# First-trip setup of the conv2 tap-sum weights: an earlier S23 split with its own semaphore, renumbered waits, and a later wait for x

A Trainium2 kernel in raw Bass, reviewed for correctness before it was run.

## The reference

~~~python
import numpy as np
import jax
import jax.numpy as jnp
def _softmax(x, axis=-1):
    return jax.nn.softmax(x, axis=axis)
def _gelu(x):
    return jax.nn.gelu(x, approximate=True)
def _silu(x):
    return jax.nn.silu(x)
def _sigmoid(x):
    return jax.nn.sigmoid(x)
def _layernorm(x, axis=-1, eps=1e-05):
    m = jnp.mean(x, axis=axis, keepdims=True)
    v = jnp.var(x, axis=axis, keepdims=True)
    return (x - m) / jnp.sqrt(v + eps)
def _scatter_add(tgt, idx, src, axis=0):
    return tgt.at[idx].add(src)
def _segment_sum(src, seg, n):
    return jax.ops.segment_sum(src, seg, n)
kernel_name = 'mk_adj_resnorm_d1_adj_r2_d3861d'
def setup_inputs(seed: int=0):
    np.random.seed(seed)
    _w = jnp.asarray
    def _rec_inputs():
        import jax
        import jax.numpy as jnp
        _gk = jax.random.key(seed)
        x = 7.22e-05 + 1 * jax.random.normal(jax.random.fold_in(_gk, 1), (32, 256, 128), jnp.float32)
        _w = (1.0 + jnp.arange(256, dtype=jnp.float32)) ** (-0.5)
        _w = _w / _w.mean()
        _pij = jnp.clip(0.015625 * _w[:, None] * _w[None, :], 0.0, 1.0)
        _a = jax.random.uniform(jax.random.fold_in(_gk, 2), (32, 256, 256)) < _pij
        _a = jnp.logical_or(_a, jnp.swapaxes(_a, -1, -2))
        _a = jnp.logical_or(_a, jnp.eye(256, dtype=bool))
        _af = _a.astype(jnp.float32)
        adj = _af
        return (x, adj)
    x, adj = _rec_inputs()
    def _L0_gnn_setup():
        import jax, jax.numpy as jnp
        import numpy as np
        from jax import lax
        DIM = 128
        EPS = 1e-05
        def _bn(h, g, b, m, v):
            scale = g / jnp.sqrt(v + EPS)
            return h * scale[None, :, None] + (b - m * scale)[None, :, None]
        def _conv1d(h, w, pad):
            return lax.conv_general_dilated(h, w, window_strides=(1,), padding=[(pad, pad)], dimension_numbers=('NCH', 'OIH', 'NCH'))
        key = jax.random.key(seed)
        ks = jax.random.split(key, 16)
        bs, n, d = (16, 1024, DIM)
        s = 0.05
        return {'x': jax.random.normal(ks[0], (bs, n, d), jnp.float32), 'mask': jnp.ones((bs, n, n), jnp.float32), 'w_se': jax.random.normal(ks[1], (3, d), jnp.float32) * s, 'b_se': jnp.zeros((3,), jnp.float32), 'conv1_w': jax.random.normal(ks[2], (d, d, 1), jnp.float32) * s, 'bn1_g': jnp.ones((d,), jnp.float32), 'bn1_b': jnp.zeros((d,), jnp.float32), 'bn1_m': jnp.zeros((d,), jnp.float32), 'bn1_v': jnp.ones((d,), jnp.float32), 'conv2_w': jax.random.normal(ks[3], (d, d, 17), jnp.float32) * s, 'bn2_g': jnp.ones((d,), jnp.float32), 'bn2_b': jnp.zeros((d,), jnp.float32), 'bn2_m': jnp.zeros((d,), jnp.float32), 'bn2_v': jnp.ones((d,), jnp.float32), 'w_msg': jax.random.normal(ks[4], (d, d), jnp.float32) * s, 'b_msg': jnp.zeros((d,), jnp.float32), 'w_ih': jax.random.normal(ks[5], (3 * d, 2 * d), jnp.float32) * s, 'b_ih': jnp.zeros((3 * d,), jnp.float32), 'w_hh': jax.random.normal(ks[6], (3 * d, d), jnp.float32) * s, 'b_hh': jnp.zeros((3 * d,), jnp.float32)}
    _L0_gnn_all = _L0_gnn_setup()
    _L0_gnn_in = {k: v for k, v in _L0_gnn_all.items() if k in ('w_se', 'b_se', 'conv1_w', 'bn1_g', 'bn1_b', 'bn1_m', 'bn1_v', 'conv2_w', 'bn2_g', 'bn2_b', 'bn2_m', 'bn2_v', 'w_msg', 'b_msg', 'w_ih', 'b_ih', 'w_hh', 'b_hh')}
    del _L0_gnn_all
    return {'x': x, 'adj': adj, 'L0_gnn_w_se': _L0_gnn_in['w_se'], 'L0_gnn_b_se': _L0_gnn_in['b_se'], 'L0_gnn_conv1_w': _L0_gnn_in['conv1_w'], 'L0_gnn_bn1_g': _L0_gnn_in['bn1_g'], 'L0_gnn_bn1_b': _L0_gnn_in['bn1_b'], 'L0_gnn_bn1_m': _L0_gnn_in['bn1_m'], 'L0_gnn_bn1_v': _L0_gnn_in['bn1_v'], 'L0_gnn_conv2_w': _L0_gnn_in['conv2_w'], 'L0_gnn_bn2_g': _L0_gnn_in['bn2_g'], 'L0_gnn_bn2_b': _L0_gnn_in['bn2_b'], 'L0_gnn_bn2_m': _L0_gnn_in['bn2_m'], 'L0_gnn_bn2_v': _L0_gnn_in['bn2_v'], 'L0_gnn_w_msg': _L0_gnn_in['w_msg'], 'L0_gnn_b_msg': _L0_gnn_in['b_msg'], 'L0_gnn_w_ih': _L0_gnn_in['w_ih'], 'L0_gnn_b_ih': _L0_gnn_in['b_ih'], 'L0_gnn_w_hh': _L0_gnn_in['w_hh'], 'L0_gnn_b_hh': _L0_gnn_in['b_hh']}
def reference(x, adj, L0_gnn_w_se, L0_gnn_b_se, L0_gnn_conv1_w, L0_gnn_bn1_g, L0_gnn_bn1_b, L0_gnn_bn1_m, L0_gnn_bn1_v, L0_gnn_conv2_w, L0_gnn_bn2_g, L0_gnn_bn2_b, L0_gnn_bn2_m, L0_gnn_bn2_v, L0_gnn_w_msg, L0_gnn_b_msg, L0_gnn_w_ih, L0_gnn_b_ih, L0_gnn_w_hh, L0_gnn_b_hh):
    import jax
    import jax.numpy as jnp
    def _L0_gnn_ref(x, mask, w_se, b_se, conv1_w, bn1_g, bn1_b, bn1_m, bn1_v, conv2_w, bn2_g, bn2_b, bn2_m, bn2_v, w_msg, b_msg, w_ih, b_ih, w_hh, b_hh):
        import jax, jax.numpy as jnp
        import numpy as np
        from jax import lax
        DIM = 128
        EPS = 1e-05
        def _bn(h, g, b, m, v):
            scale = g / jnp.sqrt(v + EPS)
            return h * scale[None, :, None] + (b - m * scale)[None, :, None]
        def _conv1d(h, w, pad):
            return lax.conv_general_dilated(h, w, window_strides=(1,), padding=[(pad, pad)], dimension_numbers=('NCH', 'OIH', 'NCH'))
        d = x.shape[-1]
        xc = jnp.transpose(x, (0, 2, 1))
        h = _bn(_conv1d(xc, conv1_w, 0), bn1_g, bn1_b, bn1_m, bn1_v)
        h = jax.nn.relu(h)
        h = _bn(_conv1d(h, conv2_w, 8), bn2_g, bn2_b, bn2_m, bn2_v)
        x_conv = jnp.transpose(jax.nn.relu(h + xc), (0, 2, 1))
        s = x @ w_se.T + b_se
        sq = jnp.sum(s * s, axis=-1)
        dist = sq[:, :, None] + sq[:, None, :] - 2.0 * jnp.einsum('bnd,bmd->bnm', s, s)
        A = jnp.exp(-dist) * mask
        msg = jax.nn.relu(x @ w_msg.T + b_msg)
        x_nmp = jnp.einsum('bnm,bmd->bnd', A, msg)
        x_in = jnp.concatenate([x_conv, x_nmp], axis=-1)
        gi = x_in @ w_ih.T + b_ih
        gh = x @ w_hh.T + b_hh
        gi_r, gi_z, gi_n = (gi[..., :d], gi[..., d:2 * d], gi[..., 2 * d:])
        gh_r, gh_z, gh_n = (gh[..., :d], gh[..., d:2 * d], gh[..., 2 * d:])
        r = jax.nn.sigmoid(gi_r + gh_r)
        z = jax.nn.sigmoid(gi_z + gh_z)
        nn_ = jnp.tanh(gi_n + r * gh_n)
        return (1.0 - z) * nn_ + z * x
    x = _layernorm(x + _L0_gnn_ref(x, adj, L0_gnn_w_se, L0_gnn_b_se, L0_gnn_conv1_w, L0_gnn_bn1_g, L0_gnn_bn1_b, L0_gnn_bn1_m, L0_gnn_bn1_v, L0_gnn_conv2_w, L0_gnn_bn2_g, L0_gnn_bn2_b, L0_gnn_bn2_m, L0_gnn_bn2_v, L0_gnn_w_msg, L0_gnn_b_msg, L0_gnn_w_ih, L0_gnn_b_ih, L0_gnn_w_hh, L0_gnn_b_hh), axis=-1)
    return x
_drawn_inputs = setup_inputs
def setup_inputs(seed=0):
    import zlib
    import numpy as np
    out = dict(_drawn_inputs(seed))
    spreads = {'L0_gnn_b_se': (0.0, 2.0),
     'L0_gnn_bn1_g': (1.0, 0.6),
     'L0_gnn_bn1_b': (0.0, 0.462),
     'L0_gnn_bn1_m': (0.0, 0.418),
     'L0_gnn_bn1_v': (1.0, 0.6),
     'L0_gnn_bn2_g': (1.0, 0.6),
     'L0_gnn_bn2_b': (0.0, 0.7),
     'L0_gnn_bn2_m': (0.0, 0.644),
     'L0_gnn_bn2_v': (1.0, 0.6),
     'L0_gnn_b_msg': (0.0, 0.278),
     'L0_gnn_b_ih': (0.0, 0.295),
     'L0_gnn_b_hh': (0.0, 0.371)}
    factors = {}
    for name, (base, spread) in spreads.items():
        noise = np.random.default_rng([zlib.crc32(name.encode()), seed]).standard_normal(out[name].shape)
        drawn = base * np.exp(spread * noise) if base else spread * noise
        out[name] = jnp.asarray(drawn.astype(out[name].dtype))
    for name, factor in factors.items():
        out[name] = (out[name] * factor).astype(out[name].dtype)
    return out
~~~

## The kernel before

This version passed the check below.

Parts that the change does not touch are left out, as marked.

~~~python
from contextlib import ExitStack
import numpy as np
import concourse.bass as bass
from concourse import mybir
ALU = mybir.AluOpType
ACT = mybir.ActivationFunctionType
F32 = mybir.dt.float32
F32R = mybir.dt.float32r
P = 128
B = 32
N = 256
TAPS = 17
PAD = 8
EPS = 1e-5
GB = 8
NG = B // GB
C = GB * N
PH = 4
NI = N // PH
J = (N + 2 * PAD) // PH
JP = PAD // PH
CH = 512
NC = C // CH
MB = N // P
NB = CH // P
TG = TAPS // 4
SL = GB * J
QS = SL // NC
STACK = 20
D2, D3, H3, F0, F1, F2, F3, E1, E3 = range(9)
NS = 9
S01, S02, S13, S23, S0123 = range(4, 9)
NSUM = 5
PRODUCTS = [
# ... lines 35 to 38 left out
NP = len(PRODUCTS)
G1, G2, B1, B2, M1, M2, V1, V2, BIR, BIZ, BHR, BHZ, BHN, BIN = range(14)
KAL, KCL, KAR, KCR, KNL, KNR, KNM = range(14, 21)
SEL, IDN = 21, 21 + P
NCST = 21 + 2 * P
ISD1, ISD2, SC1, SC2, SH1, SH2, TM1, TM2, BR, BZ, BH, BSE, BL, BRR, NSC2 = range(15)
NVEC = 15
W1, WMSG, HHR, HHZ, HHN, ICR, ICZ, ICN, IMR, IMZ, IMN = range(11)
NW = 11
NF = 3
SM = 3 + NF * P
ZW = 224
def build(nc, xt_d, xn_d, adj_d, wsm_d, wcv_d, cst_d, bmsg_d, bse_d, selb_d, out_d):
    with ExitStack() as ctx:
        def sb(name, shape, dt=F32):
            return ctx.enter_context(nc.sbuf_tensor(name, shape, dt))
        def sem(name):
            return ctx.enter_context(nc.semaphore(name))
# ... lines 57 to 61 left out
        H = sb("H", [P, PH, SL])
        EF = sb("EF", [P, 2, 10, QS])
# ... lines 64 to 77 left out
        L, R = sb("L", [P, 2, N], F32R), sb("R", [P, 2, N], F32R)
# ... lines 79 to 84 left out
        rstd = sb("rstd", [P, C // P])
        pconst = sb("pconst", [P, 4])
        A = r
        VL, VR = z, hn
        ef = EF[:, :, :, :].rearrange("p u a b -> p (u a b)")
        P1_first = xs
        P1_later = ef[:, 2 * CH:4 * CH].rearrange("p (c n) -> p c n", c=2)
        S_later = [ef[:, (j % 2) * CH:(j % 2 + 1) * CH] for j in range(3)]
        S_first = [x[:, CH:2 * CH], ef[:, SL:SL + CH], ef[:, 0:CH]]
        E_all = ef[:, 0:4 * SL].rearrange("p (c j) -> p c j", c=4)
        F_one = ef[:, 4 * SL:5 * SL]
        w_first = hn[:, 1, 0:SM]
        w_rest = adj[:, 1, :, :, :].rearrange("p b m n -> p (b m n)")[:, 0:(NW - NF) * P]
        taps = xn
        tapsum = [x[:, i * CH:(i + 1) * CH].rearrange("p (g o) -> p g o", g=TG) for i in range(4)]
        tapsum.append(r[:, 0, :].rearrange("p (g o) -> p g o", g=TG))
        x_first = r
        bank = [ctx.enter_context(nc.psum_tensor(f"bank{i}", [P, CH], F32)) for i in range(8)]
        conv1_bank = nmp_bank = [bank[0], bank[1]]
        u_bank, dist_bank, msg_bank = [bank[2], bank[4]], [bank[3], bank[4]], bank[5]
        r_bank, z_bank, in_bank, hn_bank = bank[2], bank[3], bank[4], bank[5]
        conv2_bank = turn_bank = [bank[6], bank[7]]
        x_loaded = [sem(f"x_loaded{k}") for k in range(NC)]
        x_first_loaded = [sem(f"x_first_loaded{s}") for s in range(2)]
        xs_loaded = [sem(f"xs_loaded{s}") for s in range(2)]
        xn_loaded = [sem(f"xn_loaded{k}") for k in range(NC)]
        adj_loaded = [sem(f"adj_loaded{s}") for s in range(2)]
        out_stored = [sem(f"out_stored{k}") for k in range(NC)]
        cst_loaded, bias_loaded, taps_loaded = sem("cst_loaded"), sem("bias_loaded"), sem("taps_loaded")
        small_loaded = [sem("small_loaded0"), sem("small_loaded1")]
        pconst_ready, eps_added, pool_step = sem("pconst_ready"), sem("eps_added"), sem("pool_step")
        vec_ready, bse_spread, setup_step = sem("vec_ready"), sem("bse_spread"), sem("setup_step")
        whi_ready, small_ready, gatesw_ready = sem("whi_ready"), sem("small_ready"), sem("gatesw_ready")
        tapsum_ready, cwhi_ready, cw_ready = sem("tapsum_ready"), sem("cwhi_ready"), sem("cw_ready")
        xhi_ready, x_ready = sem("xhi_ready"), sem("x_ready")
        conv1_done, h_ready = sem("conv1_done"), sem("h_ready")
        u_done, sq_ready, usum_done = sem("u_done"), sem("sq_ready"), sem("usum_done")
        lrhi_ready, lr_ready = sem("lrhi_ready"), sem("lr_ready")
        msg_done, msg_half = sem("msg_done"), sem("msg_half")
        msg_summed, msg_ready = sem("msg_summed"), sem("msg_ready")
        dist_done, exp_ready, a_ready = sem("dist_done"), sem("exp_ready"), sem("a_ready")
        nmp_done, mhi_ready, m_ready = sem("nmp_done"), sem("mhi_ready"), sem("m_ready")
        d_ready, vahi_ready, va_ready = sem("d_ready"), sem("vahi_ready"), sem("va_ready")
        e_ready, ef_ready, vbhi_ready, vb_ready = sem("e_ready"), sem("ef_ready"), sem("vbhi_ready"), sem("vb_ready")
        slot_diff, slot_hi, slot_lo = sem("slot_diff"), sem("slot_hi"), sem("slot_lo")
        conv2_done, s_ready, prod_used = sem("conv2_done"), sem("s_ready"), sem("prod_used")
        t_step, t_ready, chi_ready, c_ready = sem("t_step"), sem("t_ready"), sem("chi_ready"), sem("c_ready")
        gx_done, rhn_done, in_done, z_done = sem("gx_done"), sem("rhn_done"), sem("in_done"), sem("z_done")
        r_ready, hn_ready, z_ready, n_ready = sem("r_ready"), sem("hn_ready"), sem("z_ready"), sem("n_ready")
        gated_ready, narg_ready, diff_ready, f_ready = (
            sem("gated_ready"), sem("narg_ready"), sem("diff_ready"), sem("f_ready"))
        turn_done, y_ready = sem("turn_done"), sem("y_ready")
        stats_ready, mv_ready, rstd_ready, out_ready = (
            sem("stats_ready"), sem("mv_ready"), sem("rstd_ready"), sem("out_ready"))
        block = ctx.enter_context(nc.Block())
        def chunk(t, k):
            return t[:, k * CH:(k + 1) * CH]
        def nodes(t, b, mb):
            return t[:, b * N + mb * P:b * N + (mb + 1) * P]
        def part(t, s, k):
            return t[:, s, k * QS:(k + 1) * QS]
        def phase(t, c):
            return t[:, :].rearrange("p (b c i) -> p c b i", b=GB, c=PH)[:, c]
        def inner(c):
            return H[:, c, :].rearrange("p (b j) -> p b j", b=GB)[:, :, JP:JP + NI]
        def grid(t):
            return t.rearrange("p (b i) -> p b i", b=GB)
        def odd_e(k):
            return EF[:, k % 2, 0:4, :].rearrange("p (a two) j -> p a two j", two=2)[:, :, 1, :]
        def f32(ap):
            return ap.bitcast(F32)
        @block.sync
        def _(sp):
            def load_x(g, k):
                sp.dma_start(chunk(x, k), xt_d[g, :, k * CH:(k + 1) * CH]).then_inc(x_loaded[k], 16)
            def load_xs(g, k):
                sp.dma_start(xs[:, k % 2], xt_d[g, :, k * CH:(k + 1) * CH]).then_inc(xs_loaded[k % 2], 16)
            def load_xn(g, k):
                sp.dma_start(xn[:, NB * k:NB * k + NB, :],
                             xn_d[g, :, NB * k:NB * k + NB, :]).then_inc(xn_loaded[k], 16)
            def load_adj(g, pair):
                sp.dma_start(adj[:, pair % 2], adj_d[g, pair]).then_inc(adj_loaded[pair % 2], 16)
            def store(g, k):
                sp.wait_ge(out_ready, 4 * g + k + 1)
                sp.dma_start(out_d[g, :, NB * k:NB * k + NB, :],
                             xn[:, NB * k:NB * k + NB, :]).then_inc(out_stored[k], 16)
            def adj_rest(g):
                for pair in range(2, 4):
                    sp.wait_ge(a_ready, 8 * g + 2 * pair - 2)
                    load_adj(g, pair)
            sp.dma_start(w_first, wsm_d[:, 0:SM]).then_inc(small_loaded[0], 16)
            load_xs(0, 0)
            sp.dma_start(cst[:, :], cst_d[:, :]).then_inc(cst_loaded, 16)
            load_xs(0, 1)
            sp.dma_start(bse[:, :], bse_d[:, :]).then_inc(bias_loaded, 16)
            sp.dma_start(selb[:, :], selb_d[:, :]).then_inc(bias_loaded, 16)
            sp.dma_start(bmsg[:, :], bmsg_d[:, :]).then_inc(bias_loaded, 16)
            for k in (2, 3):
                sp.dma_start(x_first[:, k - 2], xt_d[0, :, k * CH:(k + 1) * CH]).then_inc(x_first_loaded[k - 2], 16)
            sp.dma_start(taps[:, :, :], wcv_d[:, 0:TAPS - 1, :]).then_inc(taps_loaded, 16)
            sp.dma_start(last_tap[:, :, :], wcv_d[:, TAPS - 1:TAPS, :]).then_inc(taps_loaded, 16)
            load_adj(0, 0)
            sp.dma_start(w_rest, wsm_d[:, SM:]).then_inc(small_loaded[1], 16)
            sp.wait_ge(gatesw_ready, 1)
            load_adj(0, 1)
            sp.wait_ge(cw_ready, 7)
            for k in range(NC):
                load_x(0, k)
            adj_rest(0)
            sp.wait_ge(cw_ready, NP)
            for k in range(NC):
                load_xn(0, k)
            with sp.Fori(0, NG - 1) as g:
                sp.wait_ge(t_ready, 4)
                for s in range(2):
                    sp.wait_ge(x_ready, 4 * g + s + 3)
                    load_xs(g + 1, s)
                    sp.wait_ge(a_ready, 8 * g + 2 * s + 6)
                    load_adj(g + 1, s)
                for k in range(NC):
                    if k < 2:
                        sp.wait_ge(x_ready, 4 * g + k + 5)
                        load_xs(g + 1, k + 2)
                    sp.wait_ge(diff_ready, 4 * g + k + 1)
                    load_x(g + 1, k)
                adj_rest(g + 1)
                for k in range(NC):
                    store(g, k)
                for k in range(NC):
                    sp.wait_ge(out_stored[k], 16 * g + 16)
                    load_xn(g + 1, k)
            for k in range(NC):
                store(NG - 1, k)
            for k in range(NC):
                sp.wait_ge(out_stored[k], 16 * NG)
        @block.tensor
        def _(pe):
            def mm(out, lhs, rhs, start=False, stop=False):
                return nc.tensor.matmul(out, lhs, rhs, start=start, stop=stop, skip_group_check=True)
            def three(out, w_h, w_l, v_h, v_l, start, stop):
                mm(out, w_h, v_h, start=start)
                mm(out, w_h, v_l)
                return mm(out, w_l, v_h, stop=stop)
            def conv1(g, k):
                pe.wait_ge(x_ready, 4 * g + k + 1)
                if k >= 2:
                    pe.wait_ge(h_ready, 4 * g + k - 1)
                three(conv1_bank[k % 2][:, :], w_hi[:, W1, :], w_lo[:, W1, :], chunk(x_hi, k), chunk(x_lo, k),
                      True, True).then_inc(conv1_done, 1)
            def u_rows(g, q):
                pe.wait_ge(x_ready, 4 * g + 2 * q + 2)
                for i in range(4):
                    b = 4 * q + i
                    s = slice(96 - 32 * i, ZW - 32 * i)
# ... lines 239 to 243 left out
                mm(u_bank[q][:, 0:N], cst[:, SEL:SEL + P], VL[:, q, 0:N], stop=True).then_inc(usum_done, 1)
            def messages(g, b):
                if b >= 1:
                    pe.wait_ge(msg_summed, 8 * g + b)
                pe.wait_ge(x_ready, 4 * g + b // 2 + 1)
                rows = bmsg_r[:, :].rearrange("p (o d) -> p o d", o=1).broadcast_to([2, MB, P])
                halves = msg_bank[:, :].rearrange("p (m h d) -> p m h d", m=MB, h=2)
                for mb in range(MB):
                    mm(halves[:, mb], nodes(x_hi, b, mb), w_hl[:, :, WMSG, :], start=(mb == 0))
                    mm(halves[:, mb, 0], nodes(x_lo, b, mb), w_hi[:, WMSG, :])
                mm(halves[:, :, 0], ones_r[:, :], rows, stop=True).then_inc(msg_done, 1)
            def distances(g, b):
                q, i = b // 4, b % 4
                pe.wait_ge(lr_ready, 2 * g + q + 1)
                if b >= 2:
                    pe.wait_ge(exp_ready, 8 * g + b - 1)
                elif b == 1:
                    pe.wait_ge(lrhi_ready, 2 * g + 2)
                rows = slice(32 * i, 32 * i + STACK)
                for mb in range(MB):
                    last = mm(dist_bank[b % 2][:, mb * N:(mb + 1) * N], L[rows, q, mb * P:(mb + 1) * P],
                              R[rows, q, :], start=True, stop=True)
                last.then_inc(dist_done, 1)
            def gather(g, b):
                pair = b // 2
                pe.wait_ge(msg_ready, 8 * g + b + 1)
                pe.wait_ge(a_ready, 8 * g + b + 1)
                if b % 2 == 0:
                    if pair < 2:
                        pe.wait_ge(h_ready, 4 * g + pair + 3)
                    else:
                        pe.wait_ge(m_ready, 4 * g + pair - 1)
                for mb in range(MB):
                    last = mm(nmp_bank[pair % 2][:, (b % 2) * N:(b % 2 + 1) * N], msg[:, b % 2, mb, :],
                              A[:, b % 2, mb * N:(mb + 1) * N], start=(mb == 0), stop=(mb == MB - 1))
                last.then_inc(nmp_done, 1)
            def conv2(g, n, first):
                slot, f, extra = PRODUCTS[n]
                if n == 0:
                    pe.wait_ge(va_ready, 4 * g + 4)
                if first and n >= 3:
                    pe.wait_ge(slot_lo, n - 2)
                elif n == 3:
                    pe.wait_ge(vb_ready, 4 * g)
                if first:
                    pe.wait_ge(cw_ready, n + 1)
                if not first and n < 2:
                    pe.wait_ge(y_ready, 4 * g + n - 1)
                if n >= 2:
                    if (n - 2) % 3 == 0:
                        pe.wait_ge(s_ready, 3 * g + (n - 2) // 3 + 1)
                    else:
                        pe.wait_ge(prod_used, 6 * g + (n - 2) - (n - 2) // 3)
                for t in range(TG + extra):
                    w = 4 * t if t == TG else (4 * t + f if f < 4 else TAPS + TG * (f - 4) + t)
                    vh, vl = (V[:, slot, :].rearrange("p (b j) -> p b j", b=GB)[:, :, t:t + NI]
                              for V in (V_hi, V_lo))
                    last = three(conv2_bank[n % 2][:, :], cw_hi[:, w, :], cw_lo[:, w, :], vh, vl, t == 0,
                                 t == TG + extra - 1)
                last.then_inc(conv2_done, 1)
            def mix_stage(g, first):
                if not first:
                    pe.wait_ge(r_ready, 4 * g)
                    pe.wait_ge(hn_ready, 4 * g)
                u_rows(g, 0)
                messages(g, 0)
                if not first:
                    pe.wait_ge(narg_ready, 4 * g)
                u_rows(g, 1)
                u_squares(g, 0)
                if not first:
                    turn(g - 1, NC - 1)
                u_squares(g, 1)
                for n in range(NP):
                    conv2(g, n, first)
                    if 1 <= n < GB:
                        messages(g, n)
                    if n < GB:
                        distances(g, n)
                    if n >= 1:
                        gather(g, n - 1)
            def gates(g, k):
                xk, mk, ck = ((chunk(a, k), chunk(b, k)) for a, b in ((x_hi, x_lo), (m_hi, m_lo), (c_hi, c_lo)))
                def part(out, w, v, start=False, stop=False):
                    return three(out[:, :], w_hi[:, w, :], w_lo[:, w, :], v[0], v[1], start, stop)
                if k >= 1:
                    pe.wait_ge(r_ready, 4 * g + k)
                part(r_bank, HHR, xk, start=True)
                if k >= 1:
                    pe.wait_ge(hn_ready, 4 * g + k)
# ... lines 334 to 381 left out
        def _(act):
            def v(c):
                return vec[:, c:c + 1]
            def split_x(g, k, first):
                if first and k >= 2:
                    act.wait_ge(x_first_loaded[k - 2], 16)
                    src = x_first[:, k - 2]
                else:
                    act.wait_ge(xs_loaded[k % 2], 32 * g + 16 * (k // 2) + (16 if first else 0))
                    src = xs[:, k % 2]
                if not first:
# ... lines 393 to 424 left out
            def sums_hi(g, pair):
                act.wait_ge(nmp_done, 8 * g + 2 * pair + 2)
                nc.scalar.activation(chunk(m_hi, pair), nmp_bank[pair % 2][:, :], ACT.Copy).then_inc(mhi_ready, 1)
            def early_hi(g, k):
                act.wait_ge(h_ready, 4 * g + k + 1)
                nc.scalar.activation(part(V_hi, H3, k), part(H, 3, k), ACT.Copy)
                act.wait_ge(d_ready, 4 * g + k + 1)
                nc.scalar.activation(V_hi[:, D2:D3 + 1, k * QS:(k + 1) * QS], EF[:, k % 2, 8:10, :],
                                     ACT.Copy).then_inc(vahi_ready, 1)
            def slot_high(slot, src, n):
                act.wait_ge(slot_diff, n)
                nc.scalar.activation(V_hi[:, slot, :], src, ACT.Copy).then_inc(slot_hi, 1)
            def late_hi(g, k):
                act.wait_ge(ef_ready, 4 * g + k - 3)
                nc.scalar.activation(V_hi[:, F0:F3 + 1, k * QS:(k + 1) * QS], EF[:, k % 2, 4:8, :], ACT.Copy)
                nc.scalar.activation(V_hi[:, E1:E3 + 1, k * QS:(k + 1) * QS], odd_e(k), ACT.Copy).then_inc(vbhi_ready, 1)
            def shared(g, j, first):
                act.wait_ge(conv2_done, NP * g + 3 * j + 1)
                if j == 2:
                    act.wait_ge(prod_used, 6 * g + 2)
                if first:
                    act.wait_ge(*((cw_ready, 2), (slot_diff, 4), (slot_lo, 6))[j])
                elif j == 0:
                    act.wait_ge(vb_ready, 4 * g - 1)
                nc.scalar.activation((S_first if first else S_later)[j], conv2_bank[(3 * j) % 2][:, :], ACT.Identity,
                                     bias=(v(SH2) if j == 0 else 0.0), scale=v(SC2)).then_inc(s_ready, 1)
            def relu2(g, c):
                act.wait_ge(t_ready, 4 * g + c + 1)
                nc.scalar.activation(phase(c_hi, c), inner(c), ACT.Relu).then_inc(chi_ready, 1)
            def mix_head(g):
                squares(g, 0, False)
                message_half(g, 0)
                act.wait_ge(f_ready, 4 * g)
                squares(g, 1, False)
                operands(g, 0)
                message(g, 0)
                operands(g, 1)
            def mix_stage(g, first):
                for n in range(NP):
                    if n == 0 and first:
                        slot_high(E1, E_all[:, 1], 1)
                        shared(g, 0, first)
                        weights(g, 0)
                        sum_hi(0)
                        gates_hi()
                        slot_high(F0, F_one, 2)
                    elif n == 0:
                        late_hi(g, 2)
                        late_hi(g, 3)
                        weights(g, 0)
                        shared(g, 0, first)
                    elif n % 3 == 0 and n < NP:
                        shared(g, n // 3, first)
                    if n in (5, 6, 8):
                        relu2(g, {5: 0, 6: 1, 8: 2}[n])
                    if 1 <= n < GB:
                        message_half(g, n)
                        weights(g, n)
                        message(g, n)
                    if n in (2, 4, 6, 8):
                        sums_hi(g, n // 2 - 1)
                    if first and n == 1:
                        taps_hi()
                        slot_high(F1, F_one, 3)
                    if first and n == 2:
                        sum_hi(3)
                        slot_high(E3, E_all[:, 3], 3)
                        slot_high(F2, F_one, 4)
                    if first and n == 3:
                        slot_high(F3, F_one, 5)
                relu2(g, 3)
            def gru_stage(g, last):
                for k in range(NC):
                    if not last:
                        split_x(g + 1, k, False)
                    act.wait_ge(rhn_done, 4 * g + k + 1)
                    nc.scalar.activation(r[:, k % 2, :], r_bank[:, :], ACT.Tanh, bias=v(BR), scale=0.5).then_inc(r_ready, 1)
                    nc.scalar.activation(hn[:, k % 2, :], hn_bank[:, :], ACT.Identity, bias=v(BH),
                                         scale=0.5).then_inc(hn_ready, 1)
                    if not last and k in (1, 2):
                        late_hi(g + 1, k - 1)
                    act.wait_ge(z_done, 4 * g + k + 1)
                    nc.scalar.activation(z[:, k % 2, :], z_bank[:, :], ACT.Tanh, bias=v(BZ), scale=0.5).then_inc(z_ready, 1)
                    if not last:
                        relu1(g + 1, k)
                    act.wait_ge(narg_ready, 4 * g + k + 1)
                    nc.scalar.activation(hn[:, k % 2, :], hn[:, k % 2, :], ACT.Tanh,
                                         bias=cst[:, BIN:BIN + 1]).then_inc(n_ready, 1)
                    if not last:
                        early_hi(g + 1, k)
            act.wait_ge(small_loaded[0], 16)
            nc.scalar.activation(w_hi[:, 0:NF, :], w_first[:, 3:SM].rearrange("p (a b) -> p a b", b=P),
                                 ACT.Copy).then_inc(whi_ready, 1)
            for k in range(NC):
                split_x(0, k, True)
            act.wait_ge(vec_ready, 1)
            sums = cw_hi[:, TAPS:, :].rearrange("p (s g) o -> p s g o", g=TG)
            def sum_hi(s):
                nc.scalar.activation(sums[:, s], tapsum[s], ACT.Copy).then_inc(cwhi_ready, 1)
            def taps_hi():
                nc.scalar.activation(cw_hi[:, 0:TAPS - 1, :], taps[:, :, :], ACT.Copy).then_inc(cwhi_ready, 1)
            def gates_hi():
                act.wait_ge(small_loaded[1], 16)
                nc.scalar.activation(w_hi[:, NF:, :], w_rest.rearrange("p (a b) -> p a b", b=P),
                                     ACT.Copy).then_inc(whi_ready, 1)
            relu1(0, 0)
            for k in range(1, NC):
                relu1(0, k)
                early_hi(0, k - 1)
            early_hi(0, NC - 1)
# ... lines 535 to 539 left out
            act.wait_ge(tapsum_ready, 1)
            sum_hi(4)
            message(0, 0)
            operands(0, 0)
            act.wait_ge(tapsum_ready, 3)
            sum_hi(1)
            operands(0, 1)
            sum_hi(2)
            mix_stage(0, True)
            with act.Fori(0, NG - 1) as g:
# ... lines 550 to 586 left out
        def _(dve):
# ... lines 588 to 596 left out
            TT, TS, STT = nc.vector.tensor_tensor, nc.vector.tensor_scalar, nc.vector.scalar_tensor_tensor
# ... lines 598 to 631 left out
            lo_sums, hi_sums = (c[:, TAPS:, :].rearrange("p (s g) o -> p s g o", g=TG) for c in (cw_lo, cw_hi))
            def setup_sum_lo(s, n):
                dve.wait_ge(cwhi_ready, n)
                return TT(lo_sums[:, s], tapsum[s], f32(hi_sums[:, s]), ALU.subtract)
            def setup_last_tap_lo(n):
                dve.wait_ge(cwhi_ready, n)
                return TT(cw_lo[:, TAPS - 1:TAPS, :], last_tap[:, :, :], f32(cw_hi[:, TAPS - 1:TAPS, :]),
                          ALU.subtract)
            def setup_taps_lo(f, n):
                dve.wait_ge(cwhi_ready, n)
                dst, src, hi = (t[:, 0:TAPS - 1, :].rearrange("p (g k) o -> p g k o", k=4)[:, :, f]
                                for t in (cw_lo, taps, cw_hi))
                return TT(dst, src, f32(hi), ALU.subtract)
            def split_x(g, k, first):
                dve.wait_ge(xhi_ready, 4 * g + k + 1)
                src = x_first[:, k - 2] if first and k >= 2 else xs[:, k % 2]
                TT(chunk(x_lo, k), src, f32(chunk(x_hi, k)), ALU.subtract).then_inc(x_ready, 1)
            def shifted(a, n, q):
# ... lines 650 to 668 left out
            def slot_f(c, used):
                dve.wait_ge(slot_lo if used else slot_diff, used or 1)
                nxt = E_all[:, c + 1] if c < 3 else ef[:, 1:SL + 1]
                TT(F_one, E_all[:, c], nxt, ALU.subtract).then_inc(slot_diff, 1)
            def slot_low(slot, src, n):
# ... lines 674 to 694 left out
            def mask(g, b):
# ... lines 696 to 698 left out
                TT(A[:, b % 2, :], A[:, b % 2, :], adj[:, b // 2 % 2, b % 2].rearrange("p m n -> p (m n)"),
                   ALU.mult).then_inc(a_ready, 1)
            def message_sum(g, b):
                dve.wait_ge(msg_half, 8 * g + b + 1)
                t = msg_bank[:, :].rearrange("p (m h d) -> p m h d", m=MB, h=2)
                TT(msg[:, b % 2], t[:, :, 0], msg[:, b % 2], ALU.add).then_inc(msg_summed, 1)
            def sums_lo(g, pair):
                dve.wait_ge(mhi_ready, 4 * g + pair + 1)
                TT(chunk(m_lo, pair), nmp_bank[pair % 2][:, :], f32(chunk(m_hi, pair)),
                   ALU.subtract).then_inc(m_ready, 1)
            def product(g, j, side, first):
                n = 3 * j + 1 + side
                dve.wait_ge(s_ready, 3 * g + j + 1)
                dve.wait_ge(conv2_done, NP * g + n + 1)
                if j == 0 and side == 0 and not first:
                    dve.wait_ge(vb_ready, 4 * g)
                P1 = P1_first if first else P1_later
                dst = grid(P1[:, side, :]) if j == 0 else inner(2 * (j - 1) + side)
                STT(dst, grid(conv2_bank[n % 2][:, :]), v(NSC2 if side else SC2), grid((S_first if first else S_later)[j]), ALU.mult,
                    ALU.add).then_inc(prod_used, 1)
            def conv_sum(g, c, first):
                j, side = 1 + c // 2, c % 2
                t, p1 = inner(c), grid((P1_first if first else P1_later)[:, side, :])
                dve.wait_ge(prod_used, 6 * g + 2 * j + side + 1)
                if c < 2:
# ... lines 724 to 726 left out
                    TT(p1, p1, phase(x, c + 2), ALU.add).then_inc(t_step, 1)
                else:
                    dve.wait_ge(t_step, 4 * g + 2 * (c - 2) + 2)
                    TT(t, p1, t, ALU.subtract).then_inc(t_ready, 1)
# ... lines 731 to 755 left out
            def mix_stage(g, prev):
                def norm(what, *args):
                    if prev is not None:
                        what(*args)
                def stats_done(k):
                    norm(lambda: dve.wait_ge(stats_ready, 4 * prev + k + 1))
                first = prev is None
                def late_differences(k):
                    late_differences_e(g, k)
                    late_differences_f(g, k)
                norm(message_sum, g, 0)
                norm(residual, prev, NC - 1)
                if first:
                    dve.wait_ge(va_ready, NC)
                    slots_e_low()
                    setup_sum_lo(1, 3).then_inc(cw_ready, 1)
                    operands(g, 0)
                    slots_e_high()
                    operands(g, 1)
                    setup_sum_lo(2, 4).then_inc(cw_ready, 1)
                    slot_f(0, 0)
                    mask(g, 0)
                    slot_low(E1, E_all[:, 1], 1)
                    setup_sum_lo(0, 5).then_inc(cw_ready, 1)
                else:
                    late_differences(2)
                    operands(g, 0)
                    late_differences(3)
                    late_lo(g, 2)
                    mask(g, 0)
                    late_lo(g, 3)
                    operands(g, 1)
                norm(norm_stats, prev, 0)
                product(g, 0, 0, first)
                message_sum(g, 1)
                stats_done(0)
                mask(g, 1)
                norm(norm_mean, 0)
                if first:
                    setup_gates_lo()
                    slot_low(F0, F_one, 2)
                    slot_f(1, 2)
                norm(norm_stats, prev, 1)
                norm(norm_stats, prev, 2)
                product(g, 0, 1, first)
                message_sum(g, 2)
                stats_done(2)
                mask(g, 2)
                norm(norm_mean, 1)
                norm(norm_mean, 2)
                norm(normalise, prev, 0)
                if first:
                    setup_taps_lo(0, 6).then_inc(cw_ready, 1)
                    slot_low(F1, F_one, 3)
                    setup_taps_lo(1, 6).then_inc(cw_ready, 1)
                sums_lo(g, 0)
                if first:
                    slot_f(2, 3)
                norm(norm_stats, prev, 3)
                message_sum(g, 3)
                stats_done(3)
                mask(g, 3)
                norm(norm_mean, 3)
                norm(normalise, prev, 1)
                norm(normalise, prev, 2)
                if first:
                    setup_sum_lo(3, 7).then_inc(cw_ready, 1)
                    slot_low(E3, E_all[:, 3], 4)
                    slot_low(F2, F_one, 5)
                    slot_f(3, 5)
                for k in range(NC):
                    dve.wait_ge(x_loaded[k], 16 * g + 16)
                product(g, 1, 0, first)
                message_sum(g, 4)
                conv_sum(g, 0, first)
                mask(g, 4)
                norm(normalise, prev, 3)
                sums_lo(g, 1)
                if first:
                    slot_low(F3, F_one, 6)
                    setup_taps_lo(2, 6).then_inc(cw_ready, 1)
                product(g, 1, 1, first)
                message_sum(g, 5)
                mask(g, 5)
                conv_sum(g, 1, first)
                conv_lo(g, 0)
                if first:
                    setup_taps_lo(3, 6).then_inc(cw_ready, 1)
                message_sum(g, 6)
                mask(g, 6)
                sums_lo(g, 2)
                conv_lo(g, 1)
                product(g, 2, 0, first)
                message_sum(g, 7)
                conv_sum(g, 2, first)
                mask(g, 7)
                conv_lo(g, 2)
                product(g, 2, 1, first)
                conv_sum(g, 3, first)
                sums_lo(g, 3)
                conv_lo(g, 3)
            def gru_stage(g, last):
                for k in range(NC):
                    rk, zk, hk = r[:, k % 2, :], z[:, k % 2, :], hn[:, k % 2, :]
                    if not last and k == 0:
                        split_x(g + 1, 0, False)
                    dve.wait_ge(r_ready, 4 * g + k + 1)
                    dve.wait_ge(hn_ready, 4 * g + k + 1)
                    STT(hk, rk, 1.0, hk, ALU.add, ALU.mult).then_inc(gated_ready, 1)
                    if not last and k in (1, 2):
                        late_lo(g + 1, k - 1)
                    dve.wait_ge(gated_ready, 4 * g + k + 1)
                    dve.wait_ge(in_done, 4 * g + k + 1)
                    TT(hk, hk, in_bank[:, :], ALU.add).then_inc(narg_ready, 1)
                    if k >= 1:
                        residual(g, k - 1)
                    if not last:
                        early_differences(g + 1, k)
                    dve.wait_ge(n_ready, 4 * g + k + 1)
                    TT(rk, chunk(x, k), hk, ALU.subtract).then_inc(diff_ready, 1)
                    if not last and k < 2:
                        late_differences_e(g + 1, k)
                    dve.wait_ge(diff_ready, 4 * g + k + 1)
                    dve.wait_ge(z_ready, 4 * g + k + 1)
                    STT(rk, zk, -1.0, rk, ALU.add, ALU.mult).then_inc(f_ready, 1)
                    if last and k >= 1:
                        norm_stats(g, k - 1)
                        dve.wait_ge(stats_ready, 4 * g + k)
                        if k < NC - 1:
                            norm_mean(k - 1)
                        if k == 2:
                            normalise(g, 0)
# ... lines 888 to 922 left out
            setup_last_tap_lo(1)
            message_sum(0, 0)
            setup_sum_lo(4, 2).then_inc(cw_ready, 1)
            setup_sum(1, 0, 2).then_inc(tapsum_ready, 1)
            setup_sum(2, 1, 3).then_inc(tapsum_ready, 1)
# ... lines 928 to 950 left out
def kernel(**inputs):
# ... lines 952 to 979 left out
    drams = [nc.dram_tensor(k, v.shape, F32, kind="ExternalInput").ap() for k, v in arrays.items()]
    out = nc.dram_tensor("out_dram", (NG, P, C // P, P), F32, kind="ExternalOutput").ap()
# ... lines 982 to 986 left out
~~~

## The change

The change lets the first loads of `x` start sooner. The S23 tap sum is the last of the sums parked in `x`, so its high half is now made on ScalarE just after S01 and its low half on VectorE just after `product(g, 0, 1)`. Because S23 now completes out of product order, it signals a new semaphore, `sum23_ready`; the remaining `cw_ready` and `cwhi_ready` counts are renumbered to match. VectorE also waits for `x` only just before `conv_sum(g, 0, first)`, so `product(g, 1, 0, first)` and `message_sum(g, 4)` no longer stall on the load.

~~~diff
--- before.py
+++ after.py
@@ -125,8 +125,9 @@
         dist_done, exp_ready, a_ready = sem("dist_done"), sem("exp_ready"), sem("a_ready")
         nmp_done, mhi_ready, m_ready = sem("nmp_done"), sem("mhi_ready"), sem("m_ready")
         d_ready, vahi_ready, va_ready = sem("d_ready"), sem("vahi_ready"), sem("va_ready")
         e_ready, ef_ready, vbhi_ready, vb_ready = sem("e_ready"), sem("ef_ready"), sem("vbhi_ready"), sem("vb_ready")
+        sum23_ready = sem("sum23_ready")
         slot_diff, slot_hi, slot_lo = sem("slot_diff"), sem("slot_hi"), sem("slot_lo")
         conv2_done, s_ready, prod_used = sem("conv2_done"), sem("s_ready"), sem("prod_used")
         t_step, t_ready, chi_ready, c_ready = sem("t_step"), sem("t_ready"), sem("chi_ready"), sem("c_ready")
         gx_done, rhn_done, in_done, z_done = sem("gx_done"), sem("rhn_done"), sem("in_done"), sem("z_done")
@@ -186,13 +187,13 @@
             load_adj(0, 0)
             sp.dma_start(w_rest, wsm_d[:, SM:]).then_inc(small_loaded[1], 16)
             sp.wait_ge(gatesw_ready, 1)
             load_adj(0, 1)
-            sp.wait_ge(cw_ready, 7)
+            sp.wait_ge(sum23_ready, 1)
             for k in range(NC):
                 load_x(0, k)
             adj_rest(0)
-            sp.wait_ge(cw_ready, NP)
+            sp.wait_ge(cw_ready, NP - 1)
             for k in range(NC):
                 load_xn(0, k)
             with sp.Fori(0, NG - 1) as g:
                 sp.wait_ge(t_ready, 4)
@@ -284,10 +285,12 @@
                 if first and n >= 3:
                     pe.wait_ge(slot_lo, n - 2)
                 elif n == 3:
                     pe.wait_ge(vb_ready, 4 * g)
-                if first:
-                    pe.wait_ge(cw_ready, n + 1)
+                if first and n == 6:
+                    pe.wait_ge(sum23_ready, 1)
+                elif first:
+                    pe.wait_ge(cw_ready, n + 1 if n < 6 else n)
                 if not first and n < 2:
                     pe.wait_ge(y_ready, 4 * g + n - 1)
                 if n >= 2:
                     if (n - 2) % 3 == 0:
@@ -465,8 +468,9 @@
                         slot_high(E1, E_all[:, 1], 1)
                         shared(g, 0, first)
                         weights(g, 0)
                         sum_hi(0)
+                        sum_hi(3)
                         gates_hi()
                         slot_high(F0, F_one, 2)
                     elif n == 0:
                         late_hi(g, 2)
@@ -486,9 +490,8 @@
                     if first and n == 1:
                         taps_hi()
                         slot_high(F1, F_one, 3)
                     if first and n == 2:
-                        sum_hi(3)
                         slot_high(E3, E_all[:, 3], 3)
                         slot_high(F2, F_one, 4)
                     if first and n == 3:
                         slot_high(F3, F_one, 5)
@@ -797,18 +800,20 @@
                     slot_f(1, 2)
                 norm(norm_stats, prev, 1)
                 norm(norm_stats, prev, 2)
                 product(g, 0, 1, first)
+                if first:
+                    setup_sum_lo(3, 6).then_inc(sum23_ready, 1)
                 message_sum(g, 2)
                 stats_done(2)
                 mask(g, 2)
                 norm(norm_mean, 1)
                 norm(norm_mean, 2)
                 norm(normalise, prev, 0)
                 if first:
-                    setup_taps_lo(0, 6).then_inc(cw_ready, 1)
+                    setup_taps_lo(0, 7).then_inc(cw_ready, 1)
                     slot_low(F1, F_one, 3)
-                    setup_taps_lo(1, 6).then_inc(cw_ready, 1)
+                    setup_taps_lo(1, 7).then_inc(cw_ready, 1)
                 sums_lo(g, 0)
                 if first:
                     slot_f(2, 3)
                 norm(norm_stats, prev, 3)
@@ -818,30 +823,29 @@
                 norm(norm_mean, 3)
                 norm(normalise, prev, 1)
                 norm(normalise, prev, 2)
                 if first:
-                    setup_sum_lo(3, 7).then_inc(cw_ready, 1)
                     slot_low(E3, E_all[:, 3], 4)
                     slot_low(F2, F_one, 5)
                     slot_f(3, 5)
+                product(g, 1, 0, first)
+                message_sum(g, 4)
                 for k in range(NC):
                     dve.wait_ge(x_loaded[k], 16 * g + 16)
-                product(g, 1, 0, first)
-                message_sum(g, 4)
                 conv_sum(g, 0, first)
                 mask(g, 4)
                 norm(normalise, prev, 3)
                 sums_lo(g, 1)
                 if first:
                     slot_low(F3, F_one, 6)
-                    setup_taps_lo(2, 6).then_inc(cw_ready, 1)
+                    setup_taps_lo(2, 7).then_inc(cw_ready, 1)
                 product(g, 1, 1, first)
                 message_sum(g, 5)
                 mask(g, 5)
                 conv_sum(g, 1, first)
                 conv_lo(g, 0)
                 if first:
-                    setup_taps_lo(3, 6).then_inc(cw_ready, 1)
+                    setup_taps_lo(3, 7).then_inc(cw_ready, 1)
                 message_sum(g, 6)
                 mask(g, 6)
                 sums_lo(g, 2)
                 conv_lo(g, 1)
~~~

## The check

The check is the build for the chip, then a run in the instruction-level simulator with its race detector on. The run must end, and the outputs must be finite and agree with the reference within bounds. The ways it can end:

A. it passes
B. a data race: two accesses to the same memory (SBUF, PSUM or DRAM) that nothing orders, a PSUM bank conflict among them
C. a semaphore race: a wait that different increments can meet, or an increment or clear that is not ordered with a wait and can change what the wait sees
D. deadlock or hang: instructions wait on each other for ever, whether the build finds the cycle, the simulator stops, or the run times out
E. NaN or inf turns up in an output or on the way
F. wrong values: finite, but they differ from the reference by more than the check allows
G. a read of memory that was never written or still holds another tile's data, or an access out of bounds
H. the build refuses the kernel: no space, an operand or instruction that the hardware rules do not allow, or a check of the builder such as low-precision accumulation
I. the chip stops the program with an error

## The review, before the run

**`cwhi_ready` (ScalarE to VectorE).** The visible waits fix the order as last tap 1, sum 4 at 2, sum 1 at 3, sum 2 at 4, sum 0 at 5. `sum_hi(3)` now follows `sum_hi(0)` and makes 6, and `taps_hi()` at n == 1 makes 7. `setup_sum_lo(3, 6)` and the four `setup_taps_lo(f, 7)` agree. `setup_sum_lo(0, 5)` and the earlier ones keep their numbers.

**`cw_ready` (VectorE to PE, SP, ScalarE).** The increments are now S0123 1, S02 2, S13 3, S01 4, tap0 5, tap1 6, tap2 7, tap3 8.
- PE waits for n+1 when n = 0..5, for `sum23_ready` at n = 6, then for 7 at n = 7 and 8 at n = 8. Each product gets its own weights.
- `shared` at j = 0 still needs 2, which is S02.
- SP's `sp.wait_ge(cw_ready, NP - 1)` is 8, the last read of `taps`, which is `xn`. `load_xn` therefore cannot overwrite a tap still to be read.
- All increments come from VectorE in program order, and `sum23_ready` has exactly one. No wait can be met by a different increment.

**Buffer `x` on the first trip.** This is the place that deserves the least trust, because `load_x(0, k)` now starts earlier. `x` holds `tapsum[0..3]`, and `S_first[0]` is `x[:, CH:2 * CH]`.
- Low-half reads of sums 1, 2 and 0 precede the new `setup_sum_lo(3, 6)` in VectorE order. Each waited for ScalarE's read of the same sum.
- `S_first[0]` is written by `shared(0)` and read by `product(g, 0, 0)` and `product(g, 0, 1)`. Both products stand before the instruction that increments `sum23_ready`.
- A later increment stands for earlier instructions of the same engine elsewhere in the passing version. An example is `setup_last_tap_lo(1)`, which has no increment of its own.
- The work between the new and old positions is `message_sum`, `mask`, `slot_low`, `slot_f`, `sums_lo` and `setup_taps_lo`. It touches `msg`, `A`, `adj`, `ef`, `m` and `xn` among others, never `x`.

**`tapsum[3]` ready before the earlier `sum_hi(3)`.** `sum_hi` itself carries no wait. On ScalarE it follows `shared(g, 0, first)`, which waits for `cw_ready` 2. That increment belongs to VectorE's `mix_stage`, after all the pre-stage `setup_sum` calls, so the sum has been written.

**Moved `x_loaded` waits, every trip.**
- `product(g, 1, 0)` reads a conv2 bank and `S[1]`, and writes `inner(0)` of `H`. It still waits for `s_ready` and `conv2_done`.
- `message_sum(g, 4)` reads `msg_bank` and `msg`. Neither instruction reads `x`.
- The first reader of `x` is `conv_sum(g, 0, first)`, with all four waits still ahead of it.
- VectorE's own earlier reads of `H` are closed without those waits. On the first trip `slot_f(3, 5)` waits for `slot_lo` 5. On later trips `product(g, 0, 0)` waits for `vb_ready` at 4g.
- The ScalarE read of `H` by the previous `relu2` precedes `relu1` and `h_ready`.

**PE n = 6.** It no longer waits for `cw_ready` 7. It still waits for `slot_lo` 4 (E3's low half) and `prod_used` 3. The latter is `product(1, 0)`, the last reader of conv2 bank 0 after n = 4.

**Deadlock.** `setup_sum_lo(3, 6)` needs `sum_hi(3)`, which stands before `gates_hi()`. VectorE has already passed `setup_gates_lo()`, which uses what `gates_hi()` writes. SP needs `gatesw_ready`, then `sum23_ready`, then `a_ready` 2 and 4 from `mask(1)` and `mask(3)`. All of these precede VectorE's wait for `x`. `cw_ready` 8 comes after `mask(5)`, whose adjacency pair is loaded by `adj_rest(0)` before that wait on SP.

**Other checks.** `slot_high` and `slot_low` keep the same order E1, F0, F1, E3, F2, F3. One more semaphore leaves the total near 90. No shape, dtype or arithmetic changes; only the order of independent splits does. The remaining risk is a `cw_ready` or `cwhi_ready` wait in the omitted lines that kept an old number.

Chances: A 0.93, B 0.03, C 0.005, D 0.015, E 0.003, F 0.007, G 0.005, H 0.004, I 0.001.

Forecast: A

## The result

The version passed the check.

## Which parts matter

Each of these was run through the same check:

- the change without its part at lines 194 to 289 (from `sp.wait_ge(cw_ready, NP)`) of the kernel before: deadlocked ("DeadlockException: Deadlock detected! / simulate(): machine quiescent with 9 timeline(s) still parked — deadlock: /   core 0 I-1360: parked on SemWait { wait: SyncWait { sync_type: semaphore, id: 151, ant_name: Some("nmp_done"), wait_mode: sem_ge_imm, wait_value: Some(8), wait_reg: None }, receive_overhead_ns: 8 }")
- the change without its part at lines 801 to 810 (from `message_sum(g, 2)`) of the kernel before: deadlocked ("DeadlockException: Deadlock detected! / simulate(): machine quiescent with 7 timeline(s) still parked — deadlock: /   core 0 I-1327: parked on SemWait { wait: SyncWait { sync_type: semaphore, id: 169, ant_name: Some("t_ready"), wait_mode: sem_ge_imm, wait_value: Some(1), wait_reg: None }, receive_overhead_ns: 8 }")
- the change without its part at lines 836 to 843 (from `setup_taps_lo(2, 6).then_inc(cw_ready, 1)`) of the kernel before: passed the check

## Why

**The count of `cw_ready`.** Moving S23 to `sum23_ready` leaves eight visible increments of `cw_ready` in setup: S0123, S02, S13, S01, then tap sets 0 to 3. PE takes n + 1 for n below 6, `sum23_ready` at n = 6, and n at 7 and 8. SP takes `NP - 1`, which is 8, because `product` reaches n = 3·2 + 1 + 1 = 8 and there are therefore nine products.

A run decides this place. With the old waits `sp.wait_ge(cw_ready, NP)` and `pe.wait_ge(cw_ready, n + 1)` put back, the kernel deadlocks with a waiter on `nmp_done` 8. In PE's order the wait in `conv2(0, 8, True)`, for a ninth increment that nothing issues, stands before `gather(0, 7)`. That gather brings `nmp_done` to 8, and ScalarE's `sums_hi(0, 3)` waits for 2·3 + 2 = 8. The tool text names no engine; that the printed wait is ScalarE's, and that PE is the holder, is read from the visible code.

**The one increment of `sum23_ready`.** `setup_sum_lo(3, 6).then_inc(sum23_ready, 1)` releases both SP and PE. The run without that part deadlocks with a waiter on `t_ready` 1:
- SP stands at `sp.wait_ge(sum23_ready, 1)`, ahead of `load_x(0, k)`.
- VectorE stands at `dve.wait_ge(x_loaded[k], 16 * g + 16)`, ahead of `conv_sum(g, 0, first)`.
- ScalarE's `relu2(0, 0)` at n = 5 needs `t_ready` 1, which is signalled only after that.

PE would already be held at `gather(0, 4)`, since `mask(g, 4)` also follows VectorE's wait. It never comes to its own wait at n = 6. This chain is read from the code; the printed waiter fits it.

**The thresholds on `cwhi_ready`.** `sum_hi(3)` now comes straight after `sum_hi(0)` and makes 6; `taps_hi()` makes 7. The first reader of the tap high halves is `setup_taps_lo(0, 7)`. The run that left the last two tap waits at 6 passed. VectorE had already gone past a wait for 7 earlier in its own order, and this semaphore only rises there, so the 7 on tap sets 2 and 3 is tidy but not needed.

The 7 on tap set 0 is the one that names `taps_hi()`. A 6 there would already be met by S23's high half, and the order would then rest on another wait: `message_sum(g, 2)` stands earlier on VectorE and waits for `msg_half` 3, and on ScalarE `message_half(g, 2)` follows `taps_hi()`. That reading takes one `msg_half` increment per `message_half`, as the wait's count implies; the increment itself is in omitted lines. That slip alone was not run; the run that put it back deadlocked on the missing increment and shows nothing about it.

**`x` overwritten by the first load.** SP may load after `sum23_ready`. In VectorE's order the low halves of sums 1, 2 and 0, and both readers of `S_first[0]` (`product(g, 0, 0)` and `product(g, 0, 1)`), stand before the instruction that signals it. ScalarE's reads of the sums are ordered by VectorE's waits on `cwhi_ready`. Had the new split been placed before `product(g, 0, 1)`, the load of chunk 1 could have overwritten `x[:, CH:2 * CH]` while it was still to be read (not run).

**The later `x_loaded` waits.** `product(g, 1, 0, first)` and `message_sum(g, 4)` do not read `x`. `conv_sum(g, 0, first)` does, through `phase(x, c + 2)`, and all four waits still precede it.

**Not settled.** No run isolates the moved `sum_hi(3)`, the moved `x_loaded` waits, or the first of SP's two changed waits. For these the evidence is the reading above and the pass of the whole version.

## On a chip

No chip run is shown. That `sum23_ready` stands for VectorE's earlier reads of `x` rests on the Trainium skill's page "PSUM — Partial Sum Buffer", which calls the VectorE queue strict FIFO and says that an engine-attached increment fires on completion. Whether the earlier load of `x` saves time rests on nothing shown.

## The review in hindsight

The forecast was right. The step that decided it was writing out the new numbering, "S0123 1, S02 2, S13 3, S01 4, tap0 5, tap1 6, tap2 7, tap3 8", and holding every wait against it. The run with the old SP and PE waits confirms that total: a ninth increment is never made.

The placing of `sum23_ready` after both readers of `S_first[0]` was also checked at the right spot, though no run isolates it.

One thing was left coarse. The review says that the four `setup_taps_lo(f, 7)` "agree", without asking which of the four waits hold anything. VectorE's program order shows that the first one covers the rest, and the run with 6 on tap sets 2 and 3 passed. This does not touch the forecast.

## What to carry to other kernels

When one producer leaves a counting semaphore for a semaphore of its own, list the increments again in program order and test every waiter against the new total. Here one group of waits left at the old numbers was enough to deadlock, and the parked wait that the tool printed was on another semaphore, some steps downstream. Within one engine, a wait already passed at a higher count covers later, lower waits on the same rising semaphore, provided that higher count already includes what the later instructions need, so the first consumer's threshold deserves the care. Before calling a threshold needed, look also for waits on other semaphores that already give the same order.
